# A change to a kernel

A Trainium2 kernel in raw Bass. Each change is traced through the code before it is run; then its result is given, and at the end why.

## The inputs

The reference program's inputs, by name, type and shape:

~~~text
x: float32 [8, 512, 256]
ctx_512: float32 [8, 1024, 128]
L0_attn_conv_w: float32 [256, 1, 3, 3]
L0_attn_pe_w: float32 [256, 256]
L0_attn_qkv_w: float32 [768, 256]
L0_attn_out_w: float32 [256, 256]
L0_xattn_Wk: float32 [256, 256]
L0_xattn_bk: float32 [256]
L0_xattn_Wq: float32 [256, 256]
L0_xattn_bq: float32 [256]
L0_xattn_Wv: float32 [256, 256]
L0_xattn_bv: float32 [256]
L0_xattn_Wck: float32 [128, 256]
L0_xattn_bck: float32 [256]
L0_xattn_Wcq: float32 [256, 256]
L0_xattn_bcq: float32 [256]
L0_xattn_Wcv: float32 [128, 256]
L0_xattn_bcv: float32 [256]
L0_xattn_Wp: float32 [256, 256]
L0_xattn_bp: float32 [256]
L0_ffn_signatures_raw: float32 [64, 256]
L0_ffn_knot_values: float32 [8]
L0_ffn_temperature: float32 [1]
L0_ffn_compress_w1: float32 [256, 64]
L0_ffn_compress_b1: float32 [64]
L0_ffn_compress_w2: float32 [64, 2]
L0_ffn_compress_b2: float32 [2]
L0_ffn_spline_w1: float32 [64, 2, 16]
L0_ffn_spline_b1: float32 [64, 16]
L0_ffn_spline_w2: float32 [64, 16, 1]
L0_ffn_spline_b2: float32 [64, 1]
L0_ffn_directions: float32 [64, 256]
L0_ffn_norm_gamma: float32 [256]
L0_ffn_norm_beta: float32 [256]
L0_ffn_output_scale: float32 [1]
~~~

## The kernel

This version passes the check below. Parts that the changes do not touch are left out, as marked.

~~~python
import concourse.bass as bass
from concourse import mybir
from contextlib import ExitStack
class Steps:
    def __init__(self, sem, per_batch, b):
        self.sem, self.per_batch, self.b, self.n = sem, per_batch, b, 0
    def mark(self, instruction):
        instruction.then_inc(self.sem, 1)
        self.n += 1
    def wait(self, engine):
        engine.wait_ge(self.sem, self.b * self.per_batch + self.n)
    def end(self):
        assert self.n == self.per_batch, (self.n, self.per_batch)
def decoder_layer(nc, x, xT, ctxT, conv_w, peT, qkvT, outT, Wk, bk, Wq, bq, Wv, bv, Wck, bck, Wcq, bcq,
                  Wcv, bcv, Wp, bp, signatures, knots, temperature, cw1, cb1, cw2, cb2, sw1, sb1, sw2, sb2,
                  directions, gamma, beta, output_scale, out):
    fp32 = mybir.dt.float32
    bf16 = mybir.dt.bfloat16
    ALU = mybir.AluOpType
    ACT = mybir.ActivationFunctionType
    AX = mybir.AxisListType
    B, S, D = x.shape
    CC, SC = ctxT.shape[1:]
    H, HD, P = 16, 16, 128
    KD = D // P
    NT = S // P
    NC = SC // P
    RH = S // H
    TILES = signatures.shape[0]
    CL, TPC = 8, TILES // 8
    NK = knots.shape[0]
    HID = cw1.shape[1]
    G = sw1.shape[2]
    SCALE = 1.0 / HD ** 0.5
    SHIFT = 6 * HD
    ROWS = SHIFT + 3
    RUNS = [(0, 3, 0, 0), (3, 2, 1, 0), (5, 1, 2, 0)]
    MASKED = -1.0e30
    EPS = 1e-5
    ST = CL + TILES
# ... lines 41 to 44 left out
    TABLE = T_B2 + 1
    SELF, CROSS, LATER = 0, 1, 2
    GROUP = 32
    ROUNDS = [[(CROSS, 0, 0), (CROSS, 1, 1), (CROSS, 2, 2), (SELF, 0, 3)],
              [(CROSS, 3, 0), (CROSS, 4, 1), (CROSS, 5, 2), (SELF, 1, 3)],
              [(CROSS, 6, 0), (CROSS, 7, 1), (SELF, 2, 3), (SELF, 3, 3)]]
    SCORES = [(CROSS, 0), (CROSS, 1), (CROSS, 2), (CROSS, 3), (CROSS, 4), (SELF, 3), (SELF, 2), (SELF, 1), (SELF, 0),
              (CROSS, 5), (CROSS, 6), (CROSS, 7)]
    FIRST_SCORES = [(SELF, j) for j in range(4)] + [(CROSS, j) for j in range(8)]
    SELF_MAXIMA = 9
    GROUP_TILES = [[(k, t) for r in ROUNDS for k, t, g in r if g == group] for group in range(4)]
    UNITS, CTX_UNITS = 6, 4
    PART_BUFS = 4
    FIRST = 1
    PV_FIRST = 5
    DVE_STEPS = 87
    SIG_STEPS = 20
    POOL_STEPS = 4
    ctx = ExitStack()
    with ctx:
        def sb(name, shape, dt=fp32):
            return ctx.enter_context(nc.sbuf_tensor(name, shape, dt))
        def sem(name):
            return ctx.enter_context(nc.semaphore(name))
# ... lines 69 to 98 left out
        featB = sb("featB", [P, KD, S])
        x_res = sb("x_res", [P, NT, D])
        y_sb = sb("y_sb", [P, NT, D])
        shared = sb("shared", [P, 2048])
        qk_nat = shared[:, 0:1024].bitcast(bf16).rearrange("p (i n) -> p i n", i=2 * KD)
        v_nat = shared[:, 1024:1536].bitcast(bf16).rearrange("p (t d) -> p t d", t=NT)
        o_nat = shared[:, 1536:2048].bitcast(bf16).rearrange("p (t d) -> p t d", t=NT)
        v1 = sb("v1", [P, H, 4, HD], bf16)
        k1T = sb("k1T", [P, 16, S], bf16)
        q_self, k_self = sb("q_self", [P, H, S], bf16), sb("k_self", [P, H, S], bf16)
        q_cross, k_cross = sb("q_cross", [P, H, S], bf16), sb("k_cross", [P, H, SC], bf16)
        q1T = q_cross[:, :, :].rearrange("p h n -> p (h n)")
        q1_chunks = k_self[0:HD, :, :]
        xs = q_self[:, 0:4 * KD // 2, :].rearrange("p h n -> p (h n)").bitcast(fp32).rearrange("p (k n) -> p k n", k=KD)
        v_all = sb("v_all", [P, NT + NC, H, HD + 1])
        v_head = [featB[:, p, 0:(NT + NC) * GROUP].rearrange("p (t j) -> p t j", j=GROUP) for p in range(2)]
        o_groups = featA[:, 0, :]
        gather_groups = sb("gather_groups", [P, 2 * (HD + 1)])
        work = sb("work", [P, 6144])
        y_tmp = sb("y_tmp", [P, NT, 2, HD])
        max1 = sb("max1", [P, 2, NT], bf16)
        neg1, den1, rden1 = sb("neg1", [P, 2, NT]), sb("den1", [P, 2, NT]), sb("rden1", [P, 2, NT])
        denb1 = sb("denb1", [P, 2, NT], bf16)
        max_self, max_half = sb("max_self", [P, NT]), sb("max_half", [P, 2, NT, 2])
        max_cross = sb("max_cross", [P, NT])
        max_rest = sb("max_rest", [P, 2, 2, NT])
        max_parts = sb("max_parts", [P, 2, NT, 3], bf16)
        rec = sb("rec", [P, NT, 2])
        stats, mv = sb("stats", [P, NT, 6]), sb("mv", [P, NT, 2])
        ln_var, ln_r = sb("ln_var", [P, NT]), sb("ln_r", [P, NT])
        s1 = work[:, 0:2048].bitcast(bf16).rearrange("p (a t n) -> p a t n", a=2, t=NT)
        e1 = work[:, 2048:4096].bitcast(bf16).rearrange("p (a t n) -> p a t n", a=2, t=NT)
        p1T = work[:, 4096:5120].bitcast(bf16).rearrange("p (t n) -> p t n", t=4)
        parts = work[:, 0:3072].bitcast(bf16).rearrange("p (a s n) -> p a s n", a=PART_BUFS, s=3)
        rest = work[:, 3072:4608].rearrange("p (a n) -> p a n", a=3)
        ctx_keys = [feat[:, k, :] for feat in (featA, featB) for k in range(KD)]
        ctx_parts = shared[:, 0:1536].bitcast(bf16).rearrange("p (a s n) -> p a s n", a=2, s=3)
        pT_self = [w.rearrange("p (t n) -> p t n", t=NT) for w in (work[:, 0:2048], shared[:])]
        pT_cross = work[:, 2048:6144].rearrange("p (t n) -> p t n", t=NC)
        N = NT * CL
        def piece(i, n, t=NT):
            return work[:, 512 * i:512 * i + n].rearrange("p (t n) -> p t n", t=t)
        gates, low, frac, knot_at, step_at, scores_sel = (work[:, N * i:N * (i + 1)] for i in range(6))
        at_least, segment, seg_knot, seg_step = (work[:, 512 * i:512 * i + N * n].rearrange("p (g i) -> p g i", i=n)
                                                 for i, n in ((1, NK - 2), (2, NK - 1), (3, NK - 1), (4, NK - 1)))
        c_eq, c_pick, l_eq, l_pick = (piece(6, 4 * NT * CL)[:, :, CL * i:CL * (i + 1)] for i in range(4))
        sel_all = piece(7, NT * TILES)
        expert = piece(8, NT * TILES)
        top, best = work[:, 4608:4608 + NT], work[:, 4612:4612 + NT]
        comp_in = work[:, 4640:4640 + 2 * NT].rearrange("p (t i) -> p t i", t=NT)
        comp = work[:, 4656:4656 + 2 * NT].rearrange("p (t i) -> p t i", t=NT)
        x_dir = work[:, 0:NT * D].rearrange("p (t d) -> p t d", t=NT)
        hh, hh2 = work[:, 5120:5184].rearrange("p (t g) -> p t g", t=NT), work[:, 5184:5248].rearrange("p (t g) -> p t g", t=NT)
        mag = work[:, 5248:5248 + NT]
        hT = work[0:HID, 5632:6144]
        expertT = work[0:TILES, 3072:3584]
        bank = ctx.enter_context(nc.psum_tensor("bank", [P, 8, 512], fp32))
        def bankb(i, n=1):
            return bank[:, i:i + n, :].rearrange("p a n -> p (a n)").bitcast(bf16)
        waited = {e: sem(f"waited_{n}") for n, e in (("pe", nc.tensor), ("dve", nc.vector), ("pool", nc.gpsimd), ("sp", nc.sync))}
        w_first, w_in, zeros_ready, pad_ready = sem("w_first"), sem("w_in"), sem("zeros_ready"), sem("pad_ready")
        x_in, xn_in, ctx_in = sem("x_in"), sem("xn_in"), sem("ctx_in")
        const_ready, init_step = sem("const_ready"), sem("init_step")
        sig_tr, sig_ready = sem("sig_tr"), sem("sig_ready")
        dve_step, pool_step = sem("dve_step"), sem("pool_step")
        conv_step, conv_done, pe_mm, xs_ready = (sem(n) for n in ("conv_step", "conv_done", "pe_mm", "xs_ready"))
        qk_mm, qk_evac, v_mm, v_evac = sem("qk_mm"), sem("qk_evac"), sem("v_mm"), sem("v_evac")
        qk1_in, v1_ready = sem("qk1_in"), sem("v1_ready")
        s1_mm, s1_evac, s1_neg, e1_ready = sem("s1_mm"), sem("s1_evac"), sem("s1_neg"), sem("e1_ready")
        n1_step, p1_ready, p1_tr, p1_evac = sem("n1_step"), sem("p1_ready"), sem("p1_tr"), sem("p1_evac")
        o1_mm, o1_evac = sem("o1_mm"), sem("o1_evac")
        feat_tr, feat_evac = sem("feat_tr"), sem("feat_evac")
        out_mm, res_done = sem("out_mm"), sem("res_done")
        ln_stats, ln_rstd, ln_done = sem("ln_stats"), sem("ln_rstd"), sem("ln_done")
        pj_mm, pj_hi, pj_rest, pj_mid, pj_parts = (sem(n) for n in ("pj_mm", "pj_hi", "pj_rest", "pj_mid", "pj_parts"))
        stack_in = [sem("stack_in_self"), sem("stack_in_cross"), sem("stack_in_later")]
        qk1_out = [sem(f"qk1_out{i}") for i in range(4)]
        parts_out = [sem(f"parts_out{i}") for i in range(PART_BUFS)]
        ctx_out = [sem("ctx_out0"), sem("ctx_out1")]
        ck_mm, ck_evac, ck_step, ck_parts = (sem(n) for n in ("ck_mm", "ck_evac", "ck_step", "ck_parts"))
        vj_mm, vj_evac = sem("vj_mm"), sem("vj_evac")
        s_mm, max_done = sem("s_mm"), sem("max_done")
        cross_max, q1_ready = sem("cross_max"), sem("q1_ready")
        parts_ready = [sem("parts_self"), sem("parts_cross")]
        max_tr = [sem("max_tr_self"), sem("max_tr_cross")]
        max_rows, m_step = sem("max_rows"), sem("m_step")
        sT_mm, pT_ready = sem("sT_mm"), sem("pT_ready")
        pv_mm, pv_evac, v_ready, v_pad, o_mm = (sem(n) for n in ("pv_mm", "pv_evac", "v_ready", "v_pad", "o_mm"))
        y_step, y_done = sem("y_step"), sem("y_done")
        route_mm, gelu_in, gelu_done, comp_mm = sem("route_mm"), sem("gelu_in"), sem("gelu_done"), sem("comp_mm")
        comp_b, comp_done, gate_exp, sel_ready = sem("comp_b"), sem("comp_done"), sem("gate_exp"), sem("sel_ready")
        expert_ready, expert_tr, expert_evac, gather_mm = (sem(n) for n in ("expert_ready", "expert_tr", "expert_evac", "gather_mm"))
        out_dma = sem("out_dma")
        def own_wait(engine):
            engine.sem_inc(waited[engine], 1)
        def wide(w):
            return w.rearrange("(k p) n -> p k n", p=P)
        first_weights = [(conv_sb[:], wide(conv_w)), (pe_sb[:], wide(peT)), (qkv_sb[:], wide(qkvT))]
        weights = [(wck_sb[:], Wck), (bck_col[:], bck), (out_sb[:], wide(outT)), (wq_sb[:], wide(Wq)), (wk_sb[:], wide(Wk)), (wv_sb[:], wide(Wv)),
                   (wcq_sb[:], wide(Wcq)), (wcv_sb[:], Wcv), (wp_sb[:], wide(Wp)),
                   (bq_col[:], bq), (bk_col[:], bk), (bcq_col[:], bcq),
                   (bv_row[:], bv.partition_broadcast(P)), (bcv_row[:], bcv.partition_broadcast(P)),
                   (bp_row[:], bp.partition_broadcast(P)), (gamma_row[:], gamma.partition_broadcast(P)),
                   (beta_row[:], beta.partition_broadcast(P)), (sig_raw[:], signatures),
                   (knot_row[:], knots.partition_broadcast(P)), (temp[:, 0:1], temperature.partition_broadcast(P)),
                   (scale_col[:], output_scale.partition_broadcast(P)), (cw1_sb[:], wide(cw1)),
                   (cb1_col[:], cb1.rearrange("(p o) -> p o", o=1)), (cw2_sb[:], cw2),
                   (cb2_row[:], cb2.partition_broadcast(P)), (table[:, 0:D], directions),
                   (table[:, T_W1:T_B1], sw1.rearrange("t i g -> t (i g)")), (table[:, T_B1:T_W2], sb1),
                   (table[:, T_W2:T_B2], sw2.rearrange("t g o -> t (g o)")), (table[:, T_B2:TABLE], sb2)]
        W_FIRST, W_IN = 16 * len(first_weights), 16 * len(weights)
        unit_list = [(q_self, 0, 0), (k_self, 0, 0), (q_cross, 0, 0), (q_self, 1, 0), (k_self, 1, 0), (q_cross, 1, 0)]
        unit_bias = [bq_col, bk_col, bcq_col] * 2
        ctx_units = [(k_cross, 0, 0), (k_cross, 1, 0), (k_cross, 0, S), (k_cross, 1, S)]
        unit_in = [stack_in[SELF], stack_in[SELF], stack_in[CROSS]] + [stack_in[LATER]] * 3
        unit_copies = {SELF: 2, CROSS: 1 + CTX_UNITS, LATER: 3}
        def stacks_loaded(b, group):
            return (b + 1) * 16 * len(RUNS) * unit_copies[group]
        PAIRS, CTX_PAIRS = (NT + NC) // 2, NC // 2
        HT = H // KD
        def parts_stored(b, u):
            per_batch = len(range(u % PART_BUFS, UNITS, PART_BUFS))
            return (b * per_batch + u // PART_BUFS + 1) * 16
        qk_dram = nc.dram_tensor("qk_dram", (2 * KD, P, S), bf16, kind="Internal").ap()
        parts_dram = nc.dram_tensor("parts_dram", (UNITS, 3, P, S), bf16, kind="Internal").ap()
        ctx_dram = nc.dram_tensor("ctx_dram", (CTX_UNITS, 3, P, S), bf16, kind="Internal").ap()
        block = ctx.enter_context(nc.Block())
        @block.sync
        def _(sp):
            for primed in (qk1_in, out_dma):
                sp.sem_inc(primed, FIRST)
            def load_x(b):
                sp.wait_ge(conv_done, FIRST + b * KD)
                for k in range(KD):
                    sp.dma_start(xT_pad[:, k, 1:S + 1], xT[b, k * P:(k + 1) * P, :]).then_inc(x_in, 16)
            def chunks(b):
                sp.wait_ge(sT_mm, FIRST + b * H * 8)
                own_wait(nc.sync)
                sp.wait_ge(s_mm, FIRST + b * H * 12)
                own_wait(nc.sync)
                for i in range(2 * KD):
                    sp.wait_ge(qk_evac, b * 2 * KD + i + 1)
                    sp.dma_start(qk_dram[i], qk_nat[:, i, :]).then_inc(qk1_out[i], 16)
                for i in range(2 * KD):
                    sp.wait_ge(qk1_out[i], b * 16 + 16)
                    dst = (q1_chunks if i < KD else k1T)[0:HD, 8 * (i % KD):8 * (i % KD) + 8, :]
                    sp.dma_start(dst, qk_dram[i].rearrange("(c j) s -> j c s", j=HD)).then_inc(qk1_in, 16)
            def load_context(b):
                sp.wait_ge(vj_mm, FIRST + b * PAIRS)
                own_wait(nc.sync)
                sp.wait_ge(ck_mm, FIRST + b * CTX_UNITS)
                own_wait(nc.sync)
                sp.dma_start(ctx_sb[:], ctxT[b]).then_inc(ctx_in, 16)
            def copies(unit, parts_of, signal):
                stack, m, c0 = unit
                for group, n, q_part, k_part in RUNS:
                    dst = stack[HD * group:HD * (group + n), HT * m:HT * (m + 1), c0:c0 + S]
                    if stack is q_self or stack is q_cross:
                        dst = dst.rearrange("p h n -> p (h n)")
                        src = parts_of[q_part].rearrange("(j h) n -> j (h n)", h=HT).unsqueeze(0).broadcast_to([n, HD, HT * S])
                    else:
                        src = parts_of[k_part:k_part + n].rearrange("s (j h) n -> (s j) h n", h=HT)
                    sp.dma_start(dst, src).then_inc(signal, 16)
            def batch(b, last=False):
                sp.wait_ge(ln_done, FIRST + b * 4)
                sp.dma_start(x_res[:], x[b].rearrange("(t p) d -> p t d", p=P)).then_inc(xn_in, 16)
                if not last:
                    load_x(b + 1)
                for u in range(CTX_UNITS):
                    sp.wait_ge(ck_parts, b * CTX_UNITS + u + 1)
                    sp.dma_start(ctx_dram[u].rearrange("s p n -> p s n"), ctx_parts[:, u % 2]).then_inc(ctx_out[u % 2], 16)
                    sp.wait_ge(ctx_out[u % 2], (b * 2 + u // 2 + 1) * 16)
                    copies(ctx_units[u], ctx_dram[u], stack_in[CROSS])
                sp.wait_ge(s1_mm, (b + 1) * H * NT)
                own_wait(nc.sync)
                def store(u):
                    sp.wait_ge(pj_parts, b * UNITS + u + 1)
                    sp.dma_start(parts_dram[u].rearrange("s p n -> p s n"), parts[:, u % PART_BUFS]).then_inc(parts_out[u % PART_BUFS], 16)
                def stack_up(u):
                    sp.wait_ge(parts_out[u % PART_BUFS], parts_stored(b, u))
                    copies(unit_list[u], parts_dram[u], unit_in[u])
                for u in range(UNITS):
                    store(u)
                    if 0 < u < UNITS - 2:
                        stack_up(u - 1)
                for u in range(UNITS - 3, UNITS):
                    stack_up(u)
                if not last:
                    load_context(b + 1)
                    chunks(b + 1)
                sp.wait_ge(ln_done, FIRST + 4 * (b + 1))
                sp.dma_start(out[b].rearrange("(t p) d -> p t d", p=P), y_sb[:]).then_inc(out_dma, 16)
            load_x(0)
            for dst, src in first_weights:
                sp.dma_start(dst, src).then_inc(w_first, 16)
            load_context(0)
            for dst, src in weights:
                sp.dma_start(dst, src).then_inc(w_in, 16)
            sp.wait_ge(zeros_ready, 4)
            chunks(0)
            with sp.Fori(0, B - 1) as b:
                batch(b)
            batch(B - 1, last=True)
            sp.wait_ge(out_dma, FIRST + 16 * B)
        @block.gpsimd
        def _(pool):
            for primed in (parts_ready[SELF], parts_ready[CROSS]):
                pool.sem_inc(primed, FIRST)
            n = [0]
            def init(ins):
                ins.then_inc(init_step, 1)
                n[0] += 1
                pool.wait_ge(init_step, n[0])
            nc.gpsimd.memset(xT_pad[:, :, 0:1], 0.0).then_inc(pad_ready, 1)
            nc.gpsimd.memset(xT_pad[:, :, S + 1:], 0.0).then_inc(pad_ready, 1)
            pool.wait_ge(pad_ready, 2)
            init(nc.gpsimd.memset(ident[:], 0.0))
            init(nc.gpsimd.affine_select(out=ident[:], in_=ident[:], compare_op=ALU.not_equal, fill=1.0, base=0,
                                         pattern=[[-1, P]], channel_multiplier=1))
            init(nc.gpsimd.tensor_copy(identb[:], ident[:]))
            init(nc.gpsimd.memset(mask_f[:], 0.0))
            init(nc.gpsimd.affine_select(out=mask_f[:], in_=mask_f[:], compare_op=ALU.is_ge, fill=MASKED, base=0,
                                         pattern=[[-1, P]], channel_multiplier=1))
            init(nc.gpsimd.tensor_copy(mask_q[:], mask_f[:]))
            init(nc.gpsimd.memset(mask_f[:], 0.0))
            init(nc.gpsimd.affine_select(out=mask_f[:], in_=mask_f[:], compare_op=ALU.is_ge, fill=MASKED, base=0,
                                         pattern=[[1, P]], channel_multiplier=-1))
            init(nc.gpsimd.tensor_copy(mask_k[:], mask_f[:]))
            init(nc.gpsimd.iota(first_weight[:], pattern=[[-1, CL]], base=CL, channel_multiplier=0,
                                allow_small_or_imprecise_dtypes=True))
            init(nc.gpsimd.memset(minus_half[:], -0.5))
            init(nc.gpsimd.iota(segments[:], pattern=[[1, NK - 1]], base=0, channel_multiplier=0,
                                allow_small_or_imprecise_dtypes=True))
            init(nc.gpsimd.memset(v_all[:, :, :, HD:HD + 1], 1.0))
            init(nc.gpsimd.tensor_copy(gather_groups[:, 0:HD + 1], ident[:, 3 * GROUP:3 * GROUP + HD + 1]))
            init(nc.gpsimd.tensor_copy(gather_groups[:, HD + 1:], ident[:, 0:HD + 1]))
            for g in (1, 2):
                init(nc.gpsimd.tensor_tensor(gather_groups[:, HD + 1:], gather_groups[:, HD + 1:],
                                             ident[:, g * GROUP:g * GROUP + HD + 1], ALU.add))
            nc.gpsimd.memset(work[:, 0:1], 0.0).then_inc(const_ready, 1)
            pool.wait_ge(const_ready, 1)
            def first_values(b):
                pool.wait_ge(v_evac, b * 2 + 2)
                own_wait(nc.gpsimd)
                for q in range(4):
                    for a in range(4):
                        src = v_nat[RH * q:RH * (q + 1), :, :].rearrange("p g (t a j) -> p g t a j", t=4, a=4)[:, :, :, a, :]
                        dst = v1[RH * a:RH * (a + 1), :, :, :].rearrange("p (g q) t j -> p g q t j", q=4)[:, :, q]
                        nc.gpsimd.tensor_copy(dst, src).then_inc(v1_ready, 1)
                pool.wait_ge(v1_ready, (b + 1) * 16)
                own_wait(nc.gpsimd)
            def batch(b, last=False):
                def rstd(k):
                    pool.wait_ge(ln_stats, b * 16 + 4 * k + 4)
                    own_wait(nc.gpsimd)
                    nc.gpsimd.tensor_scalar(ln_var[:], mv[:, :, 1], EPS, None, ALU.add).then_inc(pool_step, 1)
                    pool.wait_ge(pool_step, b * POOL_STEPS + k + 1)
                    nc.gpsimd.tensor_tensor(ln_r[:], ln_var[:], minus_half[:], ALU.pow).then_inc(ln_rstd, 1)
                context_parts(b)
                rstd(0)
                pool.wait_ge(pj_mm, FIRST + (b + 1) * UNITS)
                own_wait(nc.gpsimd)
                pool.wait_ge(vj_mm, FIRST + (b + 1) * PAIRS)
                own_wait(nc.gpsimd)
                for p in range(2):
                    nc.gpsimd.memset(v_head[p][:, :, HD + 1:], 0.0).then_inc(v_pad, 1)
                pool.wait_ge(vj_evac, (b + 1) * PAIRS)
                own_wait(nc.gpsimd)
                with pool.Fori(0, H // 2) as i:
                    for p in range(2):
                        h = i * 2 + p
                        u = b * H + h
                        for kind in (SELF, CROSS):
                            if kind == SELF:
                                pool.wait_ge(max_done, u * 12 + SELF_MAXIMA)
                            else:
                                pool.wait_ge(cross_max, FIRST + u + 1)
                            pool.wait_ge(max_tr[kind], FIRST + u)
                            own_wait(nc.gpsimd)
                            step = u * 6 + 3 * kind
                            top_row = max_self if kind == SELF else max_cross
                            part = max_parts[:, kind, :, :]
                            nc.gpsimd.tensor_copy(part[:, :, 0], top_row[:]).then_inc(m_step, 1)
                            pool.wait_ge(m_step, step + 1)
                            nc.gpsimd.tensor_tensor(max_rest[:, kind, 0, :], top_row[:], part[:, :, 0], ALU.subtract).then_inc(m_step, 1)
                            pool.wait_ge(m_step, step + 2)
                            own_wait(nc.gpsimd)
                            nc.gpsimd.tensor_copy(part[:, :, 1], max_rest[:, kind, 0, :]).then_inc(m_step, 1)
                            pool.wait_ge(m_step, step + 3)
                            nc.gpsimd.tensor_tensor(part[:, :, 2], max_rest[:, kind, 0, :], part[:, :, 1], ALU.subtract).then_inc(parts_ready[kind], 1)
                        pool.wait_ge(pv_mm, PV_FIRST + 4 * u - 4)
                        own_wait(nc.gpsimd)
                        nc.gpsimd.tensor_copy(v_head[p][:, :, 0:HD + 1], v_all[:, :, h, :]).then_inc(v_ready, 1)
                rstd(1)
                if not last:
                    pool.wait_ge(ln_rstd, b * 4 + 2)
                    own_wait(nc.gpsimd)
                    first_values(b + 1)
                rstd(2)
                rstd(3)
            def context_parts(b):
                pool.wait_ge(qk1_in, FIRST + (b + 1) * 16 * 2 * KD)
                own_wait(nc.gpsimd)
                for u in range(CTX_UNITS):
                    keys, part, step = ctx_keys[u], ctx_parts[:, u % 2], (b * CTX_UNITS + u) * 3
                    pool.wait_ge(ck_evac, b * CTX_UNITS + u + 1)
                    own_wait(nc.gpsimd)
                    if u >= 2:
                        pool.wait_ge(ctx_out[u % 2], (b * 2 + 1) * 16)
                        own_wait(nc.gpsimd)
                    nc.gpsimd.tensor_copy(part[:, 0, :], keys).then_inc(ck_step, 1)
                    pool.wait_ge(ck_step, step + 1)
                    nc.gpsimd.tensor_tensor(keys, keys, part[:, 0, :], ALU.subtract).then_inc(ck_step, 1)
                    pool.wait_ge(ck_step, step + 2)
                    own_wait(nc.gpsimd)
                    nc.gpsimd.tensor_copy(part[:, 1, :], keys).then_inc(ck_step, 1)
                    pool.wait_ge(ck_step, step + 3)
                    nc.gpsimd.tensor_tensor(part[:, 2, :], keys, part[:, 1, :], ALU.subtract).then_inc(ck_parts, 1)
                pool.wait_ge(ck_parts, (b + 1) * CTX_UNITS)
                own_wait(nc.gpsimd)
            first_values(0)
            with pool.Fori(0, B - 1) as b:
                batch(b)
            batch(B - 1, last=True)
        @block.scalar
        def _(act):
            for primed in (p1_evac,):
                act.sem_inc(primed, FIRST)
            def first_qk(b, *tiles):
                for i in tiles:
                    act.wait_ge(qk_mm, b * 2 * KD + i + 1)
                    if i == 0:
                        act.wait_ge(qk1_in, FIRST + b * 16 * 2 * KD)
                    nc.scalar.copy(qk_nat[:, i, :], bank[:, 6 + i % 2, :]).then_inc(qk_evac, 1)
            def first_v(b):
                for i in range(2):
                    act.wait_ge(v_mm, b * 2 + i + 1)
                    nc.scalar.copy(v_nat[:, 2 * i:2 * i + 2, :].rearrange("p a n -> p (a n)"), bank[:, 4 + i, :]).then_inc(v_evac, 1)
            def context_keys(b):
                for u in range(CTX_UNITS):
                    act.wait_ge(ck_mm, FIRST + b * CTX_UNITS + u + 1)
                    nc.scalar.activation(ctx_keys[u], bank[:, u, :], ACT.Identity, bias=bck_col[:, u % KD:u % KD + 1],
                                         scale=1.0).then_inc(ck_evac, 1)
            def first_queries(b):
                act.wait_ge(qk1_in, FIRST + (b + 1) * 16 * 2 * KD)
                for q in range(4):
                    nc.scalar.copy(q1T[0:HD, S * 4 * q:S * 4 * (q + 1)].rearrange("p (s c) -> p c s", c=16),
                                   q1_chunks[:, :, P * q:P * (q + 1)]).then_inc(q1_ready, 1)
            def batch(b, last=False):
                def exp1(h, p):
                    u = b * H + h
                    act.wait_ge(s1_neg, u + 1)
                    if not (isinstance(h, int) and h == 0):
                        act.wait_ge(p1_tr, FIRST + u - 1)
                    for t in range(NT):
                        nc.scalar.activation(e1[:, p, t, :], s1[:, p, t, :], ACT.Exp, bias=neg1[:, p, t:t + 1],
                                             scale=SCALE, accum_out=den1[:, p, t:t + 1]).then_inc(e1_ready, 1)
                def evac1(h):
                    u = b * H + h
                    act.wait_ge(p1_tr, FIRST + u + 1)
                    act.wait_ge(o1_mm, FIRST + u)
                    for i in range(2):
                        nc.scalar.copy(p1T[:, 2 * i:2 * i + 2, :].rearrange("p a n -> p (a n)"), bankb(4 + i)).then_inc(p1_evac, 1)
# ... lines 462 to 470 left out
                def features(k, dst, src):
                    act.wait_ge(feat_tr, b * 4 + k + 1)
                    nc.scalar.copy(dst[:].rearrange("p k n -> p (k n)"), src).then_inc(feat_evac, 1)
                def high(u):
                    m = unit_list[u][1]
                    act.wait_ge(pj_mm, FIRST + b * UNITS + u + 1)
                    if u == 0:
                        act.wait_ge(pv_mm, PV_FIRST + b * 4 * H)
                    elif u >= PART_BUFS:
                        act.wait_ge(parts_out[u % PART_BUFS], parts_stored(b, u - PART_BUFS))
                    nc.scalar.activation(parts[:, u % PART_BUFS, 0, :], bank[:, 4 + u % 4, :], ACT.Identity,
                                         bias=unit_bias[u][:, m:m + 1], scale=1.0).then_inc(pj_hi, 1)
                def middle(u):
                    act.wait_ge(pj_rest, b * UNITS + u + 1)
                    nc.scalar.copy(parts[:, u % PART_BUFS, 1, :], rest[:, u % 3, :]).then_inc(pj_mid, 1)
# ... lines 486 to 493 left out
                def probabilities(kind, h, p):
                    n = b * H + h
                    for u in range(4):
                        act.wait_ge(sT_mm, FIRST + n * 8 + 4 * kind + u + 1)
                        c = 2 + 2 * (u % 2)
                        if kind == SELF:
                            nc.scalar.activation(pT_self[p][:, u, P * u:S], bank[:, c, 0:S - P * u], ACT.Exp,
                                                 scale=SCALE).then_inc(pT_ready, 1)
                        else:
                            nc.scalar.activation(pT_cross[:, 2 * u:2 * u + 2, :], bank[:, c:c + 2, :], ACT.Exp,
                                                 scale=SCALE).then_inc(pT_ready, 1)
                def groups(h):
                    act.wait_ge(pv_mm, PV_FIRST + (b * H + h) * 4 + 4)
                    nc.scalar.copy(o_groups, bank[:, 6, :]).then_inc(pv_evac, 1)
                def head(h, p):
                    probabilities(SELF, h, p)
                    groups(h - 1)
                    probabilities(CROSS, h, p)
                for u in range(UNITS - PART_BUFS, UNITS):
                    act.wait_ge(parts_out[u % PART_BUFS], parts_stored(b, u))
                probabilities(SELF, 0, 0)
                probabilities(CROSS, 0, 0)
                with act.Fori(0, H // 2 - 1) as i:
                    for n in range(2):
                        head(i * 2 + (n + 1), (n + 1) % 2)
                head(H - 1, 1)
                groups(H - 1)
                features(2, featA, bank[:, 2:4, :].rearrange("p a n -> p (a n)"))
                if not last:
                    first_qk(b + 1, 0, 1)
                    first_v(b + 1)
                features(3, featB, bank[:, 2:4, :].rearrange("p a n -> p (a n)"))
                act.wait_ge(route_mm, b + 1)
                nc.scalar.activation(gates.rearrange("p (t n) -> p t n", t=NT), bank[:, 0, 0:NT * ST].rearrange("p (t n) -> p t n", t=NT)[:, :, 0:CL],
                                     ACT.Exp, scale=temp[:, 2:3]).then_inc(gate_exp, 1)
                if not last:
                    first_qk(b + 1, 2)
                act.wait_ge(sel_ready, b + 1)
                nc.scalar.activation(gates, scores_sel, ACT.Exp, scale=temp[:, 2:3]).then_inc(gate_exp, 1)
                if not last:
                    first_qk(b + 1, 3)
                act.wait_ge(gelu_in, b + 1)
                nc.scalar.activation(hT, bank[0:HID, 1, :], ACT.Gelu, bias=cb1_col[:, 0:1], scale=1.0).then_inc(gelu_done, 1)
                act.wait_ge(comp_b, b + 1)
                nc.scalar.activation(comp, comp_in, ACT.Tanh).then_inc(comp_done, 1)
                act.wait_ge(expert_tr, b + 1)
                nc.scalar.copy(expertT, bank[0:TILES, 3, :]).then_inc(expert_evac, 1)
                if not last:
                    first_queries(b + 1)
                    context_keys(b + 1)
            first_qk(0, 0, 1, 2, 3)
            first_v(0)
            first_queries(0)
            act.wait_ge(w_in, W_IN)
            act.wait_ge(const_ready, 1)
            context_keys(0)
            with act.Fori(0, B - 1) as b:
                batch(b)
            batch(B - 1, last=True)
        @block.vector
        def _(dve):
            for primed in (cross_max, conv_done, ln_done, p1_ready, o1_evac, max_rows, y_done):
                dve.sem_inc(primed, FIRST)
            nc.vector.memset(q1T, 0.0).then_inc(zeros_ready, 1)
            nc.vector.memset(k1T[:], 0.0).then_inc(zeros_ready, 1)
            nc.vector.memset(k_self[SHIFT:P, :, :], -1.0).then_inc(zeros_ready, 1)
            nc.vector.memset(k_cross[SHIFT:P, :, :], -1.0).then_inc(zeros_ready, 1)
            def convolve(b):
                dve.wait_ge(x_in, b * 16 * KD + 16 * KD)
                for k in range(KD):
                    nc.vector.tensor_scalar(xs[:, k, :], xT_pad[:, k, 0:S], conv_sb[:, k, 0:1], None, ALU.mult).then_inc(conv_step, 1)
                    dve.wait_ge(conv_step, (b * KD + k) * 2 + 1)
                    nc.vector.scalar_tensor_tensor(xs[:, k, :], xT_pad[:, k, 1:S + 1], conv_sb[:, k, 1:2],
                                                   xs[:, k, :], ALU.mult, ALU.add).then_inc(conv_step, 1)
                    dve.wait_ge(conv_step, (b * KD + k) * 2 + 2)
                    nc.vector.scalar_tensor_tensor(xs[:, k, :], xT_pad[:, k, 2:S + 2], conv_sb[:, k, 2:3],
                                                   xs[:, k, :], ALU.mult, ALU.add).then_inc(conv_done, 1)
            def add_position(b):
                dve.wait_ge(pe_mm, b * KD + KD)
                for k in range(KD):
                    nc.vector.tensor_tensor(xs[:, k, :], bank[:, 4 + k, :], xs[:, k, :], ALU.add).then_inc(xs_ready, 1)
            def batch(b, last=False):
                st = Steps(dve_step, DVE_STEPS, b)
                def do(ins):
                    st.mark(ins)
                    st.wait(dve)
                def layernorm(k, src, dst, meanwhile=None):
                    for t in range(NT):
                        st.mark(nc.vector.bn_stats(stats[:, t, :], src[:, t, :]))
                    st.wait(dve)
                    own_wait(nc.vector)
                    for t in range(NT):
                        nc.vector.bn_aggr(mv[:, t, :], stats[:, t, :]).then_inc(ln_stats, 1)
                    dve.wait_ge(ln_stats, b * 16 + 4 * k + 4)
                    if meanwhile:
                        meanwhile()
                    dve.wait_ge(ln_rstd, b * 4 + k + 1)
                    for t in range(NT):
                        ins = nc.vector.tensor_scalar(dst[:, t, :], src[:, t, :], mv[:, t, 0:1], ln_r[:, t:t + 1],
                                                      ALU.subtract, ALU.mult)
                        if t < NT - 1:
                            st.mark(ins)
                        else:
                            ins.then_inc(ln_done, 1)
                    st.wait(dve)
                    dve.wait_ge(ln_done, FIRST + b * 4 + k + 1)
                def scores1(h, p):
                    u = b * H + h
                    for t in range(NT):
                        dve.wait_ge(s1_mm, u * 4 + t + 1)
                        nc.vector.tensor_scalar(s1[:, p, t, :], bank[:, t, :], 1.0, None, ALU.mult, ALU.max,
                                                accum_out=max1[:, p, t:t + 1]).then_inc(s1_evac, 1)
                    dve.wait_ge(s1_evac, u * 4 + 4)
                    nc.vector.tensor_scalar(neg1[:, p, :], max1[:, p, :], -SCALE, None, ALU.mult).then_inc(s1_neg, 1)
                def norm1(h, p):
                    u = b * H + h
                    dve.wait_ge(e1_ready, u * 4 + 4)
                    nc.vector.tensor_copy(denb1[:, p, :], den1[:, p, :]).then_inc(n1_step, 1)
                    dve.wait_ge(n1_step, u * 2 + 1)
                    nc.vector.reciprocal(rden1[:, p, :], denb1[:, p, :]).then_inc(n1_step, 1)
                    dve.wait_ge(n1_step, u * 2 + 2)
                    for t in range(NT):
                        nc.vector.tensor_scalar(e1[:, p, t, :], e1[:, p, t, :], rden1[:, p, t:t + 1], None,
                                                ALU.mult).then_inc(p1_ready, 1)
                def out1(h):
                    u = b * H + h
                    dve.wait_ge(o1_mm, FIRST + u + 1)
                    nc.vector.tensor_copy(o_nat[:, :, bass.ts(h, HD)],
                                          bank[:, 6, 0:NT * HD].rearrange("p (t j) -> p t j", t=NT)).then_inc(o1_evac, 1)
# ... lines 623 to 634 left out
                def remainder(u):
                    m = unit_list[u][1]
                    dve.wait_ge(pj_hi, b * UNITS + u + 1)
                    if u >= 3:
                        dve.wait_ge(pj_parts, b * UNITS + u - 2)
                    nc.vector.scalar_tensor_tensor(rest[:, u % 3, :], bank[:, 4 + u % 4, :], unit_bias[u][:, m:m + 1],
                                                   parts[:, u % PART_BUFS, 0, :], ALU.add, ALU.subtract).then_inc(pj_rest, 1)
                def lowest(u):
                    dve.wait_ge(pj_mid, b * UNITS + u + 1)
                    nc.vector.tensor_tensor(parts[:, u % PART_BUFS, 2, :], rest[:, u % 3, :], parts[:, u % PART_BUFS, 1, :],
                                            ALU.subtract).then_inc(pj_parts, 1)
                def values(i):
                    dve.wait_ge(vj_mm, FIRST + b * PAIRS + i + 1)
                    row, t = (bcv_row, NT + 2 * i) if i < CTX_PAIRS else (bv_row, 2 * (i - CTX_PAIRS))
                    nc.vector.tensor_tensor(v_all[:, t:t + 2, :, 0:HD], bank[:, 2 + i % 2, :].rearrange("p (t h j) -> p t h j", t=2, h=H),
                                            row[:].rearrange("p (h j) -> p h j", h=H).unsqueeze(1).broadcast_to([P, 2, H, HD]),
                                            ALU.add).then_inc(vj_evac, 1)
# ... lines 652 to 658 left out
                def first_pair():
                    values(0)
# ... lines 661 to 682 left out
                def cross_top(h, p):
                    n = b * H + h
                    dve.wait_ge(max_done, n * 12 + 12)
                    dve.wait_ge(parts_ready[CROSS], FIRST + n)
                    nc.vector.tensor_tensor(max_cross[:], max_half[:, p, :, 0], max_half[:, p, :, 1], ALU.max).then_inc(cross_max, 1)
                def put_rows(kind, h):
                    dve.wait_ge(max_tr[kind], FIRST + b * H + h + 1)
                    stack = q_self if kind == SELF else q_cross
                    nc.vector.tensor_copy(stack[SHIFT:ROWS, h, :], bankb(7)[0:3, S * kind:S * (kind + 1)]).then_inc(max_rows, 1)
                def finish(h):
                    n = b * H + h
# ... lines 694 to 703 left out
                    def next_maxima(*places):
                        if not last:
                            for i in places:
                                maxima(h + 1, 1 - p, i)
# ... lines 708 to 729 left out
                def over_tiles(row):
                    return row[:].unsqueeze(1).broadcast_to([P, NT, D])
# ... lines 732 to 740 left out
                    def over_segments(ap, n):
                        return ap.unsqueeze(2).broadcast_to([P, N, n])
                    def over_gates(ap, n):
                        return ap.unsqueeze(1).broadcast_to([P, N, n])
# ... lines 745 to 757 left out
                def first_max(eq, pick):
                    values = gates.rearrange("p (t n) -> p t n", t=NT)
                    do(nc.vector.tensor_reduce(top, values, AX.X, ALU.max))
                    do(nc.vector.tensor_tensor(eq, values, top.unsqueeze(2).broadcast_to([P, NT, CL]), ALU.is_equal))
                    do(nc.vector.tensor_tensor(eq, eq, first_weight[:].unsqueeze(1).broadcast_to([P, NT, CL]), ALU.mult))
                    do(nc.vector.tensor_reduce(best, eq, AX.X, ALU.max))
                    do(nc.vector.tensor_tensor(pick, eq, best.unsqueeze(2).broadcast_to([P, NT, CL]), ALU.is_equal))
# ... lines 765 to 787 left out
                def column(i):
                    return comp[:, :, i:i + 1].broadcast_to([P, NT, G])
# ... lines 790 to 807 left out
                st.end()
            dve.wait_ge(w_first, W_FIRST)
            dve.wait_ge(pad_ready, 2)
            convolve(0)
            add_position(0)
            dve.wait_ge(w_in, W_IN)
            dve.wait_ge(const_ready, 1)
            q0, q1 = sig_work[:, 0, :], sig_work[:, 1, :]
            setup = [0]
            def link(ins):
                ins.then_inc(sig_ready, 1)
                setup[0] += 1
                dve.wait_ge(sig_ready, setup[0])
# ... lines 821 to 825 left out
            SIG_NAT = setup[0]
# ... lines 827 to 844 left out
        def _(pe):
# ... lines 846 to 849 left out
            def project(dst, lhsT, rhs, tiles=KD):
                for k in range(tiles):
                    last = mm(dst, lhsT(k), rhs(k), start=(k == 0), stop=(k == tiles - 1))
                return last
            def position(b):
                pe.wait_ge(conv_done, FIRST + b * KD + KD)
                for m in range(KD):
                    project(bank[:, 4 + m, :], lambda k: pe_sb[:, k, P * m:P * (m + 1)], lambda k: xs[:, k, :]).then_inc(pe_mm, 1)
            def first_qk(b, *tiles):
                for i in tiles:
                    if i >= 2:
                        pe.wait_ge(qk_evac, b * 2 * KD + i - 1)
                    project(bank[:, 6 + i % 2, :], lambda k: qkv_sb[:, k, P * i:P * (i + 1)], lambda k: xs[:, k, :]).then_inc(qk_mm, 1)
            def first_v(b):
                for i in range(NT):
                    last = project(bank[:, 4 + i // 2, D * (i % 2):D * (i % 2 + 1)], lambda k: xs[:, k, P * i:P * (i + 1)],
                                   lambda k: qkv_sb[:, k, 2 * D:3 * D])
                    if i % 2:
                        last.then_inc(v_mm, 1)
            def context_keys(b):
                pe.wait_ge(ctx_in, b * 16 + 16)
                for u, (_, m, c0) in enumerate(ctx_units):
                    mm(bank[:, u, :], wck_sb[:, P * m:P * (m + 1)], ctx_sb[:, c0:c0 + S], start=True, stop=True).then_inc(ck_mm, 1)
            def batch(b, last_batch=False):
                def scores1(h, static):
                    u = b * H + h
                    for t in range(NT):
                        if not static:
                            pe.wait_ge(s1_evac, u * 4 + (t - 3))
                        mm(bank[:, t, :], q1T[:, bass.ds(h * S + P * t, P)],
                           k1T[:, :, bass.ts(h, RH)], start=True, stop=True).then_inc(s1_mm, 1)
# ... lines 881 to 907 left out
                def head1(h, p):
                    if not (isinstance(h, int) and h == H - 1):
                        scores1(h + 1, False)
                    pv1(h - 2)
                    transpose1(h - 1, 1 - p)
# ... lines 913 to 926 left out
                def token_out(w):
                    for t in range(NT):
                        last = project(bank[:, t // 2, D * (t % 2):D * (t % 2 + 1)], lambda k: featA[:, k, P * t:P * (t + 1)],
                                       lambda k: w[:, k, :])
                        if t % 2:
                            last.then_inc(out_mm, 1)
                def to_features(src, first_bank):
                    for t in range(NT):
                        for k in range(KD):
                            last = nc.tensor.transpose(bank[:, first_bank + k, P * t:P * (t + 1)], src[:, t, P * k:P * (k + 1)], ident[:])
                    last.then_inc(feat_tr, 1)
                def unit(u):
                    m = unit_list[u][1]
                    if u >= 4:
                        pe.wait_ge(pj_rest, b * UNITS + u - 3)
                    w = (wq_sb, wk_sb, wcq_sb)[u % 3]
                    project(bank[:, 4 + u % 4, :], lambda k: w[:, k, P * m:P * (m + 1)], lambda k: featB[:, k, :]).then_inc(pj_mm, 1)
# ... lines 944 to 968 left out
                def scores(h, i, order=SCORES, static=False):
                    kind, j = order[i]
                    if not (static and i < 2):
                        pe.wait_ge(max_done, (b * H + h) * 12 + i - 1)
                    if kind == SELF:
                        n = P * (j + 1)
                        mm(bank[:, i % 2, 0:n], q_self[0:SHIFT, h, P * j:n], k_self[0:SHIFT, h, 0:n], start=True, stop=False)
                        mm(bank[:, i % 2, P * j:n], identb[:], mask_q[:], start=False, stop=True).then_inc(s_mm, 1)
                    else:
                        mm(bank[:, i % 2, :], q_cross[0:SHIFT, h, P * (j // 2):P * (j // 2 + 1)],
                           k_cross[0:SHIFT, h, S * (j % 2):S * (j % 2 + 1)], start=True, stop=True).then_inc(s_mm, 1)
                def max_transpose(kind, h):
                    n = b * H + h
                    pe.wait_ge(parts_ready[kind], FIRST + n + 1)
                    pe.wait_ge(max_rows, FIRST + n * 2 + kind)
                    for t in range(NT):
                        last = nc.tensor.transpose(bankb(7)[0:3, S * kind + P * t:S * kind + P * (t + 1)],
                                                   max_parts[:, kind, t, :], identb[:])
                    last.then_inc(max_tr[kind], 1)
                def scoresT(kind, h, u, static=False):
# ... lines 989 to 994 left out
                    if kind == SELF:
                        w = S - P * u
                        mm(bank[:, c, 0:w], k_self[0:ROWS, h, P * u:P * (u + 1)], q_self[0:ROWS, h, P * u:S], start=True, stop=False)
                        mm(bank[:, c, 0:P], identb[:], mask_k[:], start=False, stop=True).then_inc(sT_mm, 1)
                    else:
                        for i in range(2):
                            t = 2 * u + i
                            last = mm(bank[:, c + i, :], k_cross[0:ROWS, h, P * t:P * (t + 1)], q_cross[0:ROWS, h, :], start=True, stop=True)
                        last.then_inc(sT_mm, 1)
                def pv(h, p, r):
# ... lines 1005 to 1019 left out
                def sum_groups(h):
                    pe.wait_ge(pv_evac, b * H + h + 1)
                    w = 2 * (HD + 1)
                    for t in range(NT):
                        last = mm(bank[:, 6, w * t:w * (t + 1)], o_groups[:, P * t:P * (t + 1)], gather_groups[:],
                                  start=True, stop=True)
                    last.then_inc(o_mm, 1)
                def head(h, p, first=False, last=False):
                    def next_scores(*places):
                        if not last:
                            for i in places:
                                scores(h + 1, i)
                    def outputs(r):
                        if not first:
                            pv(h - 1, 1 - p, r)
# ... lines 1035 to 1074 left out
                with pe.Fori(HT // 2 - 1, H // 2 - 1) as i:
                    for p in range(2):
                        head(i * 2 + (p + 1), (p + 1) % 2)
                head(H - 1, 1, last=True)
                for r in range(len(ROUNDS)):
                    pv(H - 1, 1, r)
                sum_groups(H - 1)
                if not last_batch:
                    position(b + 1)
                pe.wait_ge(y_step, (b + 1) * H * 2)
                to_features(y_sb, 2)
                pe.wait_ge(feat_evac, b * 4 + 3)
                token_out(wp_sb)
                if not last_batch:
                    pe.wait_ge(xs_ready, (b + 1) * KD + KD)
                    first_qk(b + 1, 0, 1)
                    first_v(b + 1)
                pe.wait_ge(ln_done, FIRST + b * 4 + 2)
                to_features(y_sb, 2)
                pe.wait_ge(feat_evac, b * 4 + 4)
                for t in range(NT):
                    last = project(bank[:, 0, ST * t:ST * (t + 1)], lambda k: featB[:, k, P * t:P * (t + 1)], lambda k: sigT[:, k, :])
                last.then_inc(route_mm, 1)
                project(bank[0:HID, 1, :], lambda k: cw1_sb[:, k, :], lambda k: featB[:, k, :]).then_inc(gelu_in, 1)
                if not last_batch:
                    first_qk(b + 1, 2, 3)
                pe.wait_ge(gelu_done, b + 1)
                for t in range(NT):
                    last = mm(bank[:, 2, 2 * t:2 * t + 2], hT[:, P * t:P * (t + 1)], cw2_sb[:], start=True, stop=True)
                last.then_inc(comp_mm, 1)
                pe.wait_ge(expert_ready, b * NT + NT)
                own_wait(nc.tensor)
                for t in range(NT):
                    last = nc.tensor.transpose(bank[0:TILES, 3, P * t:P * (t + 1)], expert[:, t, :], ident[:])
                last.then_inc(expert_tr, 1)
                pe.wait_ge(expert_evac, b + 1)
                if not last_batch:
                    pe.wait_ge(qk_evac, (b + 2) * 2 * KD)
                    pe.wait_ge(v_evac, (b + 2) * 2)
                for t in range(NT):
                    last = mm(bank[:, 4 + t, 0:TABLE], expertT[:, P * t:P * (t + 1)], table[:], start=True, stop=True)
                last.then_inc(gather_mm, 1)
                if not last_batch:
                    pe.wait_ge(comp_b, b + 1)
                    context_keys(b + 1)
            pe.wait_ge(w_first, W_FIRST)
            position(0)
            pe.wait_ge(xs_ready, KD)
            first_qk(0, 0, 1)
            first_v(0)
            first_qk(0, 2, 3)
            pe.wait_ge(const_ready, 1)
            pe.wait_ge(w_in, W_IN)
            pe.wait_ge(sig_ready, 5)
            for k in range(KD):
                last = nc.tensor.transpose(bank[:, 0, TILES * k:TILES * (k + 1)], sig_work[:, 0, P * k:P * (k + 1)],
                                           ident[0:TILES, 0:TILES])
            last.then_inc(sig_tr, 1)
            pe.wait_ge(sig_ready, SIG_STEPS)
            context_keys(0)
            with pe.Fori(0, B - 1) as b:
                batch(b)
            batch(B - 1, last_batch=True)
_OUT = ((8, 512, 256), "float32")
def kernel(**inputs):
    import numpy as np
    import concourse.bacc as bacc
    from concourse.bass_utils import run_bass_kernel_spmd
    nc = bacc.Bacc("TRN2", target_bir_lowering=False, num_devices=1)
    given = {k: np.asarray(v) for k, v in inputs.items()}
    def attn(n):
        return given["L0_attn_" + n]
    arrays = {"x": given["x"], "xT": given["x"].transpose(0, 2, 1), "ctxT": given["ctx_512"].transpose(0, 2, 1),
              "conv_w": attn("conv_w")[:, 0, :, 1], "peT": attn("pe_w").T, "qkvT": attn("qkv_w").T, "outT": attn("out_w").T}
    for n in ("Wk", "bk", "Wq", "bq", "Wv", "bv", "Wck", "bck", "Wcq", "bcq", "Wcv", "bcv", "Wp", "bp"):
        arrays[n] = given["L0_xattn_" + n]
    for n in ("signatures_raw", "knot_values", "temperature", "compress_w1", "compress_b1", "compress_w2", "compress_b2",
              "spline_w1", "spline_b1", "spline_w2", "spline_b2", "directions", "norm_gamma", "norm_beta", "output_scale"):
        arrays[n] = given["L0_ffn_" + n]
    for n in ("Wq", "Wk", "Wcq", "Wck"):
        w = arrays[n]
        arrays[n] = w.reshape(w.shape[0], 2, 8, 16).transpose(0, 1, 3, 2).reshape(w.shape)
    for n in ("bq", "bk", "bcq", "bck"):
        arrays[n] = arrays[n].reshape(2, 8, 16).transpose(2, 1, 0).reshape(128, 2)
    arrays = {n: np.ascontiguousarray(a) for n, a in arrays.items()}
    args = [nc.dram_tensor(n, a.shape, mybir.dt.from_np(a.dtype), kind="ExternalInput").ap() for n, a in arrays.items()]
    out = nc.dram_tensor("out", _OUT[0], mybir.dt.float32, kind="ExternalOutput").ap()
    decoder_layer(nc, *args, out)
    return run_bass_kernel_spmd(nc, [arrays], core_ids=[0]).results[0]["out"]
~~~

## The check

Each version is built for the chip and then run in the instruction-level simulator with its race detector on. The run must end, and the outputs must be finite and agree with the reference within bounds. A version can fail by a data race, a semaphore race, a deadlock, NaN or inf, wrong values, a read of memory that it has not written, or a refusal by the build. The simulator fills memory that was never written with NaN and refuses most reads of bytes that still belong to an earlier tile.

## Change 1, to the kernel above

~~~diff
--- before.py
+++ after.py
@@ -156,7 +156,7 @@
         def bankb(i, n=1):
             return bank[:, i:i + n, :].rearrange("p a n -> p (a n)").bitcast(bf16)
         waited = {e: sem(f"waited_{n}") for n, e in (("pe", nc.tensor), ("dve", nc.vector), ("pool", nc.gpsimd), ("sp", nc.sync))}
-        w_first, w_in, zeros_ready, pad_ready = sem("w_first"), sem("w_in"), sem("zeros_ready"), sem("pad_ready")
+        w_first, w_in, zeros_ready, pad_ready, minus_ones = (sem(n) for n in ("w_first", "w_in", "zeros_ready", "pad_ready", "minus_ones"))
         x_in, xn_in, ctx_in = sem("x_in"), sem("xn_in"), sem("ctx_in")
         const_ready, init_step = sem("const_ready"), sem("init_step")
         sig_tr, sig_ready = sem("sig_tr"), sem("sig_ready")
@@ -294,7 +294,7 @@
             load_context(0)
             for dst, src in weights:
                 sp.dma_start(dst, src).then_inc(w_in, 16)
-            sp.wait_ge(zeros_ready, 4)
+            sp.wait_ge(zeros_ready, 2)
             chunks(0)
             with sp.Fori(0, B - 1) as b:
                 batch(b)
@@ -337,6 +337,9 @@
                                              ident[:, g * GROUP:g * GROUP + HD + 1], ALU.add))
             nc.gpsimd.memset(work[:, 0:1], 0.0).then_inc(const_ready, 1)
             pool.wait_ge(const_ready, 1)
+            nc.gpsimd.memset(k_self[SHIFT:P, :, :], -1.0).then_inc(minus_ones, 1)
+            nc.gpsimd.memset(k_cross[SHIFT:P, :, :], -1.0).then_inc(minus_ones, 1)
+            pool.wait_ge(minus_ones, 2)
             def first_values(b):
                 pool.wait_ge(v_evac, b * 2 + 2)
                 own_wait(nc.gpsimd)
@@ -556,8 +559,6 @@
                 dve.sem_inc(primed, FIRST)
             nc.vector.memset(q1T, 0.0).then_inc(zeros_ready, 1)
             nc.vector.memset(k1T[:], 0.0).then_inc(zeros_ready, 1)
-            nc.vector.memset(k_self[SHIFT:P, :, :], -1.0).then_inc(zeros_ready, 1)
-            nc.vector.memset(k_cross[SHIFT:P, :, :], -1.0).then_inc(zeros_ready, 1)
             def convolve(b):
                 dve.wait_ge(x_in, b * 16 * KD + 16 * KD)
                 for k in range(KD):
@@ -1132,6 +1133,7 @@
             last.then_inc(sig_tr, 1)
             pe.wait_ge(sig_ready, SIG_STEPS)
             context_keys(0)
+            pe.wait_ge(minus_ones, 2)
             with pe.Fori(0, B - 1) as b:
                 batch(b)
             batch(B - 1, last_batch=True)
~~~

### Trace

1. The hunks in order.
 - Semaphore list: one new name, `minus_ones`; the other four are made under the same names.
 - SP: `sp.wait_ge(zeros_ready, 4)` becomes 2.
 - GpSimd: two memsets of -1.0 into `k_self[SHIFT:P, :, :]` and `k_cross[SHIFT:P, :, :]`, each incrementing `minus_ones`, then `pool.wait_ge(minus_ones, 2)`.
 - Vector: the same two memsets are removed, with their two increments of `zeros_ready`.
 - PE: `pe.wait_ge(minus_ones, 2)` after `context_keys(0)`, before the loop.

2. Semaphore hunk. The generator unpacks five names into five targets. `minus_ones` is incremented only by the two GpSimd memsets, so its final value is 2, and both waiters ask for 2. No partial set of increments can meet either wait, and nothing clears it. The printed list of semaphores is below the 256 on the core, of which some are reserved.

3. SP hunk. Remaining increments of `zeros_ready`: `nc.vector.memset(q1T, 0.0)` and `nc.vector.memset(k1T[:], 0.0)`, giving 2. A wait for 4 would have hung; 2 asks for both and no more. What relied on it? `chunks(0)` writes `k_self[0:16]` and `k1T[0:16]` by DMA. The `k1T` zeroing is covered by the count of 2. `q1T` is a view of all of `q_cross`; ACT writes its rows 0..15 in `first_queries` after `qk1_in`, which SP's DMAs raise after the wait. Both zero fills therefore still precede their overwrites.

4. Does a DMA now meet the moved memsets without order? With HD=16, SHIFT = 6*16 = 96, so they cover partitions 96..127. SP's writes into `k_self` are rows 0..15 in `chunks` and, through RUNS, `stack[HD * group:HD * (group + n)]`: groups 0..2 give 0..47, groups 3..4 give 48..79, group 5 gives 80..95. `k_cross` gets the same 0..95. No byte is shared with 96..127, so unordered timing is harmless. ACT's read of `q1_chunks` is also rows 0..15. `xs` lies in `q_self`, another tensor.

5. GpSimd operands. Both targets are SBUF bf16 tiles starting at partition 96, with 32 partitions; k_self has 16*S elements per partition, k_cross 16*SC. The dim-0 step is one row and later dims stay in the row. GpSimd may write SBUF, and the value -1.0 is exact in bf16. PSUM is not touched. Legal.

6. GpSimd neighbours. Before them: `memset(work[:, 0:1])` with a wait on `const_ready`; after them: `first_values(0)`, which waits on `v_evac` and then does `own_wait`. The two memsets touch different tensors and read nothing, so cores running apart cannot read stale bytes between them. `const_ready` is raised before them, so ACT, DVE and PE are not delayed through it.

7. Could the PE wait hang? GpSimd reaches the memsets through its own `init_step`, `pad_ready` and `const_ready` waits only, all met by its own earlier instructions. It needs nothing from PE first. PE's earlier prologue needs `w_first`, `xs_ready`, `w_in` and `sig_ready`, none of which is raised after `minus_ones`. No cycle.

8. Readers of the -1 rows. `scores` reads `k_self[0:SHIFT, ...]`, rows 0..95, so it is not concerned. `scoresT` reads `k_self[0:ROWS, ...]` and `k_cross[0:ROWS, ...]`, ROWS = 99, so rows 96..98 are needed. Part of `scoresT`'s waits are left out. But all of it runs inside `batch`, behind `pe.wait_ge(minus_ones, 2)` on PE. Is a wait just before a loop enough, given TensorE's ability to pull weight loads ahead? The increments are attached to the memsets, so by the Trainium skill's GPSIMD page they fire when data has landed on all eight cores; and the wait holds PE's stream before any instruction of the loop. Unlike an increment on a trailing nop with no wait or drain before it, this one signals completion.

9. First and later batches. At b=0 the rows hold -1.0. Nothing printed writes rows 96..127 of `k_self` or `k_cross` later: `put_rows` writes `q_self` or `q_cross` rows 96..98 only. So middle and last batches reread the same constants, as before; the one-time wait suffices. Values match the removed fills exactly.

10. Vector hunk. The removed block carried no waits. The next vector work, `convolve(0)`, waits on `x_in` and `pad_ready` and touches `xT_pad`, `xs`, `conv_sb`. `DVE_STEPS` counts `dve_step` marks and the memsets were not among them, so `st.end()` is unaffected. GpSimd and Vector may contend for the shared port, a matter of time only.

11. Weighing. The riskiest new access is PE's read of rows 96..98 in `scoresT`, formerly reached through SP's wait on `zeros_ready`; `pe.wait_ge(minus_ones, 2)` now closes it directly. Next is SP's DMA beside the memsets, closed by the disjoint partitions 0..95 and 96..127. No fault was found; the forecast is that the version passes.

Verdict before the run: it passes the check (chance of passing: 95 in 100).

### Result

The version passed the check.

## Why change 1 passed

A near version failed with a data race:

~~~text
RaceCondition: Serialization hazard (Pool instruction with Q7 core 6 writing SBUF partitions 96-111 then Pool instruction with Q7 core 0 writing SBUF partitions 96-111): the earlier instruction is Pool instruction #25 and engine Pool is only synchronized with Pool instructions through #24 when the current instruction issues; two Q7 cores both reading, or both writing, the same 16 SBUF partitions at the same time can corrupt data and hang the Pool engine (seen on trn2 hardware). Make the Pool engine wait for the earlier instruction's completion before it issues the current one.
Earlier instruction:
[cut]
~~~

From that version to this one:

~~~diff
--- before.py
+++ after.py
@@ -337,4 +337,5 @@
                                              ident[:, g * GROUP:g * GROUP + HD + 1], ALU.add))
             nc.gpsimd.memset(work[:, 0:1], 0.0).then_inc(const_ready, 1)
+            pool.wait_ge(const_ready, 1)
             nc.gpsimd.memset(k_self[SHIFT:P, :, :], -1.0).then_inc(minus_ones, 1)
             nc.gpsimd.memset(k_cross[SHIFT:P, :, :], -1.0).then_inc(minus_ones, 1)
~~~

The place most easily broken is on GpSimd, between `nc.gpsimd.memset(work[:, 0:1], 0.0)` and the first added memset, `k_self[SHIFT:P, :, :]`. The first starts at partition 0, so its core 6 writes partitions 96-111. The second starts at SHIFT = 6 * 16 = 96, and cores are counted from the operand's start partition, so its core 0 writes partitions 96-111. The tensors differ, but the partitions are the same.

The rule comes from the message: two Q7 cores must not both read, or both write, the same 16 partitions at once. The Trainium skill's GPSIMD page adds that consecutive Pool instructions are no barrier between cores.

`pool.wait_ge(const_ready, 1)`, which already stood before the change, holds the k_self memset until the work memset has completed. The near version lacks just that line there, and its message names cores 6 and 0 on 96-111; Pool instruction #25 is likely the work memset.

The two new memsets both start at 96, so the same core serves the same partitions in both and no wait is needed between them. PE's reads of rows 96..98 are covered by `pe.wait_ge(minus_ones, 2)`, since both counts come from memset completions.

On a chip. No chip run of this version is shown, and a pass in the simulator leaves that open.

The trace in hindsight. The outcome was right, but its main risk was missed. Step 6 lists the wait on `const_ready` yet argues safety only for the two added memsets, which "touch different tensors and read nothing"; that answers stale reads and not two cores writing the same partitions, and it leaves out the work memset before them; the wait it passed over is what decides the near version. Step 11 accordingly ranks PE's read as riskiest.

Step 7 is false in its list: "PE's earlier prologue needs `w_first`, `xs_ready`, `w_in` and `sig_ready`" omits `conv_done`, `qk_evac`, `const_ready` and `ctx_in`. None of these comes after `minus_ones` in the printed code, so its conclusion holds.

Step 8 leans on `scoresT`, partly left out, but its place inside `batch` is printed. The pass settles the hang and the values in the simulator only.

To carry over. When a memset moves to GpSimd with an operand starting at another partition than its neighbour's, map each core from each start and require a completion wait or an explicit drain where two cores would write the same 16 partitions, even in different tensors.
